# A change to a kernel

A Trainium2 kernel in raw Bass. Each change is traced through the code before it is run; then its result is given, and at the end why.

## The inputs

The reference program's inputs, by name, type and shape:

~~~text
L0_attn_x: float32 [1, 1024, 256]
L0_attn_Wqkv: float32 [256, 768]
L0_attn_bqkv: float32 [768]
L0_attn_Wo: float32 [256, 256]
L0_attn_bo: float32 [256]
L0_ffn_w_gate: float32 [256, 1024]
L0_ffn_w_up: float32 [256, 1024]
L0_ffn_w_down: float32 [1024, 256]
L1_attn_in_proj_w: float32 [1024, 256]
L1_attn_conv_w: float32 [512, 4]
L1_attn_conv_b: float32 [512]
L1_attn_x_proj_w: float32 [48, 512]
L1_attn_dt_proj_w: float32 [512, 16]
L1_attn_dt_proj_b: float32 [512]
L1_attn_A_log: float32 [512, 16]
L1_attn_D: float32 [512]
L1_attn_out_proj_w: float32 [256, 512]
L1_ffn_gate_w: float32 [16, 256]
L1_ffn_w_gate_up: float32 [16, 256, 352]
L1_ffn_w_down: float32 [16, 176, 256]
L1_ffn_shared_gate_up: float32 [256, 704]
L1_ffn_shared_down: float32 [352, 256]
~~~

## The kernel

This version passes the check below. Parts that the changes do not touch are left out, as marked.

~~~python
from contextlib import ExitStack
import numpy as np
import concourse.bass as bass
from concourse import mybir
F32 = mybir.dt.float32
BF16 = mybir.dt.bfloat16
U32 = mybir.dt.uint32
ALU = mybir.AluOpType
ACT = mybir.ActivationFunctionType
AX = mybir.AxisListType
P = 128
T = 1024
NT = T // P
TH = 512
NH = T // TH
TPH = TH // P
D = 256
KD = D // P
HEADS = 16
HD = D // HEADS
HPT = HEADS // KD
G = 4
NG = HEADS // G
VC = 32
SPLIT = 3
KROWS = 6 * HD
KX = KROWS + SPLIT
EPS = 1e-5
FF = 1024
FB = FF // P
GS = 4
DI = 512
KI = DI // P
NS = 16
RANK = 16
BC = 2 * NS
XD = 3 * BC + RANK
TAPS = 4
E = 16
EI = 176
EH = EI // 2
SHARED = 2
EX = E + SHARED
DMA = 16
QK_ORDER = [(0, 0), (0, 1), (2, 0), (2, 1), (1, 0), (1, 1), (3, 0), (3, 1)]
UNITS = [(j, tt, h) for j in range(G) for tt in range(NT) for h in range(tt // TPH + 1)]
UNITS_BY = [0, 2, 5, 10, 16, 23, 31, 40, 48]
COLS = {"b_qk": (0, 4), "conv_w": (4, 20), "conv_b": (20, 24), "dt_b": (24, 28), "skip": (28, 32),
        "a_log": (32, 32 + KI * NS)}
NCOLS = 32 + KI * NS
def out_bank(tt):
    return 3 if tt < TPH else 2 + tt % 2
def build(nc, a, out, scratch):
    ctx = ExitStack()
    with ctx:
        def sb(name, shape, dt=F32):
            return ctx.enter_context(nc.sbuf_tensor(name, shape, dt))
        def sem(name):
            return ctx.enter_context(nc.semaphore(name))
        ps = ctx.enter_context(nc.psum_tensor("ps", [P, 8, TH], F32))
        psb = ps[:, :, :].rearrange("p b n -> p (b n)").bitcast(BF16).rearrange("p (b n) -> p b n", b=8)
        ident = sb("ident", [P, P])
        masks = sb("masks", [P, 2, P], BF16)
        identb, causal = masks[:, 0, :], masks[:, 1, :]
# ... lines 65 to 67 left out
        x_feat = sb("x_feat", [P, KD, T])
# ... lines 69 to 72 left out
        ARENA = 46500
        arena = sb("arena", [P, ARENA])
        at = [0]
        def take(words):
            lo = at[0]
            at[0] += words
            assert at[0] <= ARENA, at[0]
            return arena[:, lo:lo + words]
        def take_b(n):
            return take(n // 2).bitcast(BF16)
# ... lines 83 to 86 left out
        o_feat = take(NG * T).rearrange("p (g t) -> p g t", g=NG)
# ... lines 88 to 91 left out
        w_qkv = take(KD * 3 * D).rearrange("p (k n) -> p k n", k=KD)
        bias_vo = take(2 * D).rearrange("p (b n) -> p b n", b=2)
        b_q4 = take(KD)
        nmax = take(NH * NT * G).rearrange("p (h t j) -> p h t j", h=NH, t=NT)
        nmax_r = take(NT * G).rearrange("p (t j) -> p t j", t=NT)
        nmax_p = take_b(NT * SPLIT * G).rearrange("p (t c j) -> p t c j", t=NT, c=SPLIT)
        nmax_f = take_b(T)
        v_aug = take(NT * HEADS * VC).rearrange("p (s h c) -> p s h c", s=NT, h=HEADS)
        q_st = take_b(HEADS * T).rearrange("p (h t) -> p h t", h=HEADS)
        k_st = take_b(HEADS * T).rearrange("p (h t) -> p h t", h=HEADS)
        overlay = at[0]
        qk_full = take(8 * TH).rearrange("p (i t) -> p i t", i=8)
        qk_part = take_b(SPLIT * 4 * T).rearrange("p (c m t) -> p c m t", c=SPLIT, m=4)
        at[0] = overlay
        probs = take(8 * T).rearrange("p (b t) -> p b t", b=8)
# ... lines 107 to 123 left out
        RING = 3
# ... lines 125 to 168 left out
        parts_out = [sem(f"parts_out{i}") for i in range(4)]
        st_loaded = [sem(f"st_loaded{i}") for i in range(2)]
        nmax_loaded = [sem(f"nmax_loaded{i}") for i in range(NG)]
        stored = sem("stored")
        bias_ready = sem("bias_ready")
        qk_ready = sem("qk_ready")
        qk_taken = sem("qk_taken")
        qk_rest = sem("qk_rest")
        qk_mid = sem("qk_mid")
        parts_ready = sem("parts_ready")
        v_ready = sem("v_ready")
        v_taken = sem("v_taken")
        ones_ready = sem("ones_ready")
        max_ready = sem("max_ready")
        max_taken = sem("max_taken")
        nmax_parts = sem("nmax_parts")
        nmaxT_ready = sem("nmaxT_ready")
        nmax_feat = sem("nmax_feat")
        scores_ready = sem("scores_ready")
        probs_ready = sem("probs_ready")
        pv_done = sem("pv_done")
        o_taken = sem("o_taken")
# ... lines 191 to 256 left out
        block = ctx.enter_context(nc.Block())
        rq = scratch.rearrange("m c p t -> m (c p) t")
        @block.sync
        def _(sp):
            for k in range(KD):
                sp.dma_start(w_qkv[:, k, :], a["w_qkv"][:, k, :]).then_inc(ld_wqkv, DMA)
                sp.dma_start(x_feat[:, k, :], a["x_feat"][:, k, :]).then_inc(ld_x, DMA)
            sp.dma_start(cols[:, :], a["cols"]).then_inc(ld_small, DMA)
            sp.dma_start(bias_vo[:, :, :], a["bias_vo"]).then_inc(ld_small, DMA)
            sp.dma_start(masks[:, :, :], a["masks"].bitcast(BF16)).then_inc(ld_small, DMA)
            sp.dma_start(ident[:, :], a["ident"]).then_inc(ld_small, DMA)
            for pair in range(KD):
                for m, st in ((pair, q_st), (KD + pair, k_st)):
                    order = 2 * pair + (m >= KD)
                    sp.wait_ge(parts_ready, 2 * (order + 1))
                    sp.dma_start(scratch[m].rearrange("c p t -> p c t"), qk_part[:, :, m, :]).then_inc(parts_out[m], DMA)
                for m, st in ((pair, q_st), (KD + pair, k_st)):
                    sp.wait_ge(parts_out[m], DMA)
                    heads = slice(pair * HPT, (pair + 1) * HPT)
                    runs = [(0, 0, 3), (3, 0, 2), (5, 0, 1)] if m < KD else \
                        [(0, 0, 1), (1, 0, 1), (2, 0, 1), (3, 1, 1), (4, 1, 1), (5, 2, 1)]
                    for slot, c, n in runs:
                        src = scratch[m, c:c + n].rearrange("c (r h) t -> (c r) (h t)", h=HPT)
                        sp.dma_start(st[slot * HD:(slot + n) * HD, heads, :], src.rearrange("r (h t) -> r h t", h=HPT)).then_inc(st_loaded[pair], DMA)
            sp.dma_start(x_tok[:, :, :], a["x_tok"]).then_inc(ld_tok, DMA)
            sp.dma_start(w_o[:, :, :], a["w_o"]).then_inc(ld_wo, DMA)
            for g in range(NG):
                sp.wait_ge(nmax_feat, g + 1)
                for c in range(SPLIT):
                    sp.dma_start(q_st[KROWS + c:KROWS + c + 1, G * g:G * g + G, :], nmax_f[c * G:(c + 1) * G, :]).then_inc(nmax_loaded[g], DMA)
            sp.dma_start(w_g[:, :, :, :], a["w_g"]).then_inc(ld_ffw, DMA)
            sp.dma_start(w_u[:, :, :, :], a["w_u"]).then_inc(ld_ffw, DMA)
            sp.dma_start(w_d[:, :, :], a["w_d"]).then_inc(ld_ffw, DMA)
            sp.wait_ge(pv_done, NG * NT)
            sp.dma_start(w_in[:, :, :], a["w_in"]).then_inc(ld_mamba, DMA)
            sp.dma_start(w_xp[:, :, :], a["w_xp"]).then_inc(ld_mamba, DMA)
            sp.dma_start(w_dt[3 * BC:XD, :], a["w_dt"]).then_inc(ld_mamba, DMA)
            sp.dma_start(pick[0:3 * BC, :, :], a["pick"].bitcast(BF16)).then_inc(ld_mamba, DMA)
            sp.dma_start(w_out[:, :, :], a["w_out"]).then_inc(ld_mamba, DMA)
            sp.wait_ge(down_ready, NT)
            sp.dma_start(w_r[:, :, :], a["w_r"]).then_inc(ld_router, DMA)
            sp.dma_start(iota_e[:, :], a["iota_e"]).then_inc(ld_router, DMA)
            for e in range(EX):
                if e >= RING:
                    sp.wait_ge(edn_ready, (e - RING + 1) * NT)
                sp.dma_start(w_gu[:, e % RING, :, :], a["w_gu"][e]).then_inc(ld_expert[e % RING], DMA)
                sp.dma_start(w_dn[0:EH, e % RING, :, :], a["w_dn"][e]).then_inc(ld_expert[e % RING], DMA)
            for h in range(NH):
                sp.wait_ge(norm_ready, 3 * NT + (h + 1) * TPH)
                sp.dma_start(out[:, h * TPH:(h + 1) * TPH, :], x_tok[:, h * TPH:(h + 1) * TPH, :]).then_inc(stored, DMA)
            sp.wait_ge(stored, NH * DMA)
        @block.gpsimd
        def _(pool):
            nc.gpsimd.memset(v_aug[:, :, :, HD:VC], 1.0).then_inc(ones_ready, 1)
            pool.wait_ge(ones_ready, 1)
            nc.gpsimd.memset(k_st[KROWS:KX, :, :], 1.0).then_inc(ones_ready, 1)
            pool.wait_ge(ones_ready, 2)
            nc.gpsimd.memset(minus_half[:, :], -0.5).then_inc(ones_ready, 1)
            pool.wait_ge(ld_tok, DMA)
            pool.wait_ge(ld_small, 4 * DMA)
            nc.gpsimd.tensor_tensor(x_tok[:, :, :], x_tok[:, :, :],
                                    bias_vo[:, 1, :].unsqueeze(1).broadcast_to([P, NT, D]), ALU.add).then_inc(xb_ready, 1)
            def inverse_deviation(layer, h):
                n = layer * NH + h + 1
                tts = slice(h * TPH, (h + 1) * TPH)
                pool.wait_ge(stats_ready, n)
                nc.gpsimd.tensor_tensor(rstd[:, tts], mv[:, tts, 1], minus_half[:, tts], ALU.pow).then_inc(rstd_ready, 1)
            for layer in range(2):
                for h in range(NH):
                    inverse_deviation(layer, h)
            pool.wait_ge(kept_ready, NH * FB)
            pool.wait_ge(down_ready, NT)
            nc.gpsimd.memset(x_in[:, :, 0:TAPS - 1], 0.0).then_inc(zero_ready, 1)
            nc.gpsimd.memset(combine[:, :, E:EX], 1.0).then_inc(zero_ready, 1)
            for i in range(NH * KI):
                h, k = divmod(i, KI)
                pool.wait_ge(dt_done, i + 1)
                nc.gpsimd.tensor_tensor(dtx[:, k, h * TH:(h + 1) * TH], dt_[:, k, h * TH:(h + 1) * TH],
                                        xa[:, k, h * TH:(h + 1) * TH], ALU.mult).then_inc(u_done, 1)
            pool.wait_ge(u_done, NH * KI)
            for i in range(NH * NS):
                h, n = divmod(i, NS)
                pool.wait_ge(b_copied, i + 1)
                if i >= 2:
                    pool.wait_ge(scanned, KI * (i - 1))
                nc.gpsimd.tensor_tensor(dBx[:, i % 2, :, :], dtx[:, :, h * TH:(h + 1) * TH],
                                        b_sb[:, i % 2, :].unsqueeze(1).broadcast_to([P, KI, TH]),
                                        ALU.mult).then_inc(dBx_ready, 1)
                if i == NS + 6:
                    inverse_deviation(2, 0)
            inverse_deviation(2, 1)
            pool.wait_ge(y_acc, NH * NS)
            nc.gpsimd.memset(zeros[0:1, :], 0.0).then_inc(zero_ready, 1)
            for h in range(NH):
                inverse_deviation(3, h)
        @block.tensor
        def _(pe):
            pe.wait_ge(ld_wqkv, KD * DMA)
            pe.wait_ge(ld_x, KD * DMA)
            for i, (m, h) in enumerate(QK_ORDER):
                for k in range(KD):
                    mm = nc.tensor.matmul(ps[:, i, :], w_qkv[:, k, m * P:(m + 1) * P],
                                          x_feat[:, k, h * TH:(h + 1) * TH], start=(k == 0), stop=(k == KD - 1))
                mm.then_inc(qk_ready, 1)
            for tt in range(NT):
                pe.wait_ge(qk_taken, tt + 1)
                for k in range(KD):
                    mm = nc.tensor.matmul(ps[:, tt, 0:D], x_feat[:, k, tt * P:(tt + 1) * P],
                                          w_qkv[:, k, 2 * D:3 * D], start=(k == 0), stop=(k == KD - 1))
                mm.then_inc(v_ready, 1)
            def bank_free(n):
                if n < 2:
                    pe.wait_ge(v_taken, n + 1)
                    return
                g, u = divmod(n - 2, len(UNITS) + 1)
                if u == len(UNITS):
                    pe.wait_ge(nmax_feat, g + 1)
                else:
                    pe.wait_ge(max_taken, g * len(UNITS) + u + 1)
            def max_unit(g, u):
                n = g * (len(UNITS) + 1) + u
                j, tt, h = UNITS[u]
                bank_free(n)
                head, bank = G * g + j, n % 2
                w = min(TH, (tt + 1) * P - h * TH)
                diagonal = h == tt // TPH
                mm = nc.tensor.matmul(ps[:, bank, 0:w], q_st[0:KROWS, head, tt * P:(tt + 1) * P],
                                      k_st[0:KROWS, head, h * TH:h * TH + w], start=True, stop=not diagonal)
                if diagonal:
                    mm = nc.tensor.matmul(ps[:, bank, w - P:w], causal, identb, start=False, stop=True)
                mm.then_inc(max_ready, 1)
            def max_transposes(g):
                n = (g + 1) * (len(UNITS) + 1) - 1
                bank_free(n)
                pe.wait_ge(nmax_parts, g + 1)
                for tt in range(NT):
                    mm = nc.tensor.transpose(psb[0:SPLIT * G, n % 2, tt * P:(tt + 1) * P],
                                             nmax_p[:, tt, :, :].rearrange("p c j -> p (c j)"), identb)
                mm.then_inc(nmaxT_ready, 1)
            def score(g, st, j):
                n = (g * NT + st) * G + j
                if n >= 2:
                    pe.wait_ge(probs_ready, n - 1)
                else:
                    pe.wait_ge(v_taken, 2 * n + 4)
                head, b = G * g + j, 2 + 2 * (n % 2)
                for h in range(st // TPH, NH):
                    lo = max(st * P, h * TH)
                    diagonal = h == st // TPH
                    mm = nc.tensor.matmul(ps[:, b + h, lo - h * TH:TH], k_st[0:KX, head, st * P:(st + 1) * P],
                                          q_st[0:KX, head, lo:(h + 1) * TH], start=True, stop=not diagonal)
                    if diagonal:
                        mm = nc.tensor.matmul(ps[:, b + h, lo - h * TH:lo - h * TH + P], identb, causal,
                                              start=False, stop=True)
                mm.then_inc(scores_ready, 1)
            def values(g, st):
                r = g * NT + st
                pe.wait_ge(probs_ready, G * (r + 1))
                if st == 0 and g:
                    pe.wait_ge(o_taken, g)
                elif st == 0:
                    pe.wait_ge(v_taken, NT)
                for h in range(st // TPH, NH):
                    lo = max(st * P, h * TH)
                    for j in range(G):
                        mm = nc.tensor.matmul(ps[VC * j:VC * (j + 1), 6 + h, lo - h * TH:TH],
                                              v_aug[:, st, G * g + j, :],
                                              probs[:, (G * r + j) % 8, lo:(h + 1) * TH],
                                              start=(st == 0), stop=(st == TPH * (h + 1) - 1))
                mm.then_inc(pv_done, 1)
            pe.wait_ge(ones_ready, 3)
            pe.wait_ge(ld_small, 4 * DMA)
            pe.wait_ge(st_loaded[0], 9 * DMA)
            for u in range(len(UNITS)):
                max_unit(0, u)
            max_transposes(0)
            for g in range(NG):
                if g + 1 == NG // 2:
                    pe.wait_ge(st_loaded[1], 9 * DMA)
                pe.wait_ge(nmax_loaded[g], SPLIT * DMA)
                for st in range(NT):
                    for j in range(G):
                        score(g, st, j)
                        if g + 1 < NG:
                            lo, n = UNITS_BY[st], UNITS_BY[st + 1] - UNITS_BY[st]
                            for u in range(lo + j * n // G, lo + (j + 1) * n // G):
                                max_unit(g + 1, u)
                    if st or g:
                        values(*divmod(g * NT + st - 1, NT))
                if g + 1 < NG:
                    max_transposes(g + 1)
            values(NG - 1, NT - 1)
            def o_transposes(tt):
                if tt >= 2:
                    pe.wait_ge(o_norm, tt - 1)
                for g in range(NG):
                    mm = nc.tensor.transpose(ps[:, tt % 2, g * P:(g + 1) * P], o_feat[:, g, tt * P:(tt + 1) * P], ident[:, :])
                mm.then_inc(oT_ready, 1)
            def o_back(tt):
                pe.wait_ge(o_norm, tt + 1)
                if tt >= 2:
                    pe.wait_ge(onf_ready, tt - 1)
                for k in range(KD):
                    mm = nc.tensor.transpose(ps[:, 2 + tt % 2, k * P:(k + 1) * P], o_tok[:, tt % 2, k * P:(k + 1) * P], ident[:, :])
                mm.then_inc(oN_ready, 1)
# ... lines 462 to 479 left out
            pe.wait_ge(o_taken, NG)
# ... lines 481 to 542 left out
            def broadcast_b(i):
                h, n = divmod(i, NS)
                if i:
                    pe.wait_ge(b_copied, i)
                nc.tensor.matmul(ps[:, 0, :], pick[0:3 * BC, n, :], bc3[0:3 * BC, h * TH:(h + 1) * TH],
                                 start=True, stop=True).then_inc(b_ready, 1)
            def broadcast_c(i):
                h, n = divmod(i, NS)
                if i >= 2:
                    pe.wait_ge(cmul_done, i - 1)
                nc.tensor.matmul(ps[:, 1 + i % 2, :], pick[0:3 * BC, NS + n, :], bc3[0:3 * BC, h * TH:(h + 1) * TH],
                                 start=True, stop=True).then_inc(c_ready, 1)
# ... lines 555 to 562 left out
            def mamba_out(tt):
                pe.wait_ge(ym_ready, (tt // TPH + 1) * KI)
                pe.wait_ge(y_ready, 2 * NT + (tt if tt < TPH else tt - 1))
                for k in range(KI):
                    mm = nc.tensor.matmul(ps[:, out_bank(tt), 0:D], dtx[:, k, tt * P:(tt + 1) * P], w_out[:, k, :],
                                          start=(k == 0), stop=(k == KI - 1))
                mm.then_inc(mout_ready, 1)
# ... lines 570 to 611 left out
            def expert_transposes(n):
                pe.wait_ge(eh_ready, n + 1)
                if n >= 2:
                    pe.wait_ge(ef_ready, n - 1)
                for c in range(2):
                    mm = nc.tensor.transpose(ps[0:EH, 6 + n % 2, c * P:(c + 1) * P], e_h[:, n % 2, c * EH:(c + 1) * EH], ident[:, :])
                mm.then_inc(eT_ready, 1)
            def expert_down(n):
                e, tt = divmod(n, NT)
                pe.wait_ge(ef_ready, n + 1)
                for c in range(2):
                    mm = nc.tensor.matmul(ps[:, tt // 2, tt % 2 * D:(tt % 2 + 1) * D], e_f[0:EH, n % 2, c, :], w_dn[0:EH, e % RING, c, :],
                                          start=False, stop=(e == EX - 1 and c == 1 and tt % 2 == 1))
                mm.then_inc(edn_ready, 1)
# ... lines 626 to 633 left out
        def _(act):
            act.wait_ge(ld_small, 4 * DMA)
            act.wait_ge(bias_ready, 1)
            for i, (m, h) in enumerate(QK_ORDER):
                act.wait_ge(qk_ready, i + 1)
                bias = b_q4[:, m:m + 1] if m < KD else cols[:, m:m + 1]
                scale = HD ** -0.5 if m < KD else 1.0
                nc.scalar.activation(qk_full[:, i, :], ps[:, i, :], ACT.Identity, bias=bias, scale=scale)
                nc.scalar.activation(qk_part[:, 0, m, h * TH:(h + 1) * TH], ps[:, i, :], ACT.Identity,
                                     bias=bias, scale=scale).then_inc(qk_taken, 1)
            def evacuate(g):
                act.wait_ge(pv_done, NT * (g + 1))
                nc.scalar.activation(o_feat[:, g, :], ps[:, 6:8, :].rearrange("p b n -> p (b n)"),
                                     ACT.Copy).then_inc(o_taken, 1)
            for n in range(NG * NT * G):
                r, g = n // G, n // (G * NT)
                st = r % NT
                act.wait_ge(scores_ready, n + 1)
                if r >= 2:
                    act.wait_ge(pv_done, r - 1)
                elif n == 0:
                    act.wait_ge(parts_out[0], DMA)
                    act.wait_ge(parts_out[1], DMA)
                    act.wait_ge(parts_out[2], DMA)
                    act.wait_ge(parts_out[3], DMA)
                b = 2 + 2 * (n % 2)
                nc.scalar.activation(probs[:, n % 8, st * P:T],
                                     ps[:, b:b + 2, :].rearrange("p b n -> p (b n)")[:, st * P:T],
                                     ACT.Exp).then_inc(probs_ready, 1)
                if r % NT == 0 and n % G == G - 1 and g:
                    evacuate(g - 1)
            evacuate(NG - 1)
            for tt in range(NT):
# ... lines 667 to 669 left out
                nc.scalar.activation(o_nf[:, tt % 2, :, :], ps[:, 2 + tt % 2, 0:D].rearrange("p (k t) -> p k t", k=KD),
                                     ACT.Copy).then_inc(onf_ready, 1)
            def features(layer, h):
                act.wait_ge(xT_ready, layer * NH + h + 1)
                nc.scalar.activation(x_feat[:, :, h * TH:(h + 1) * TH], ps[:, 6:8, :], ACT.Copy).then_inc(feat_ready, 1)
            def magnitude(n):
                h, b = divmod(n, FB)
                q = n // GS % 2
                act.wait_ge(ffh_ready, n + 1)
                if n >= 2 * GS:
                    act.wait_ge(kept_ready, (n // GS - 1) * GS)
                nc.scalar.activation(ff_a[:, q, b % GS, :], ff_h[:, q, b % GS, :], ACT.Abs).then_inc(abs_ready, 1)
# ... lines 682 to 698 left out
            def act_x(h):
                t = slice(h * TH, (h + 1) * TH)
                for k in range(KI):
                    act.wait_ge(conv_done, h * KI + k + 1)
                    nc.scalar.activation(xa[:, k, t], xa[:, k, t], ACT.Silu).then_inc(xa_ready, 1)
# ... lines 704 to 729 left out
            def copy_b(i):
                act.wait_ge(b_ready, i + 1)
                if i >= 2:
                    act.wait_ge(dBx_ready, i - 1)
                nc.scalar.activation(b_sb[:, i % 2, :], ps[:, 0, :], ACT.Copy).then_inc(b_copied, 1)
# ... lines 735 to 762 left out
        def _(dve):
            done = [0]
            def link(ins):
                done[0] += 1
                ins.then_inc(vec_own, 1)
                dve.wait_ge(vec_own, done[0])
            dve.wait_ge(ld_small, 4 * DMA)
            nc.vector.tensor_scalar(b_q4[:, :], cols[:, 0:KD], HD ** -0.5, None, ALU.mult).then_inc(bias_ready, 1)
            for i, (m, h) in enumerate(QK_ORDER):
                t = slice(h * TH, (h + 1) * TH)
                dve.wait_ge(qk_taken, i + 1)
                link(nc.vector.tensor_tensor(qk_full[:, i, :], qk_full[:, i, :], qk_part[:, 0, m, t], ALU.subtract))
                link(nc.vector.tensor_copy(qk_part[:, 1, m, t], qk_full[:, i, :]))
                nc.vector.tensor_tensor(qk_part[:, 2, m, t], qk_full[:, i, :], qk_part[:, 1, m, t],
                                        ALU.subtract).then_inc(parts_ready, 1)
            for tt in range(NT):
                dve.wait_ge(v_ready, tt + 1)
                nc.vector.tensor_tensor(v_aug[:, tt, :, 0:HD], ps[:, tt, 0:D].rearrange("p (h d) -> p h d", h=HEADS),
                                        bias_vo[:, 0, :].rearrange("p (h d) -> p h d", h=HEADS),
                                        ALU.add).then_inc(v_taken, 1)
            for g in range(NG):
                for u, (j, tt, h) in enumerate(UNITS):
                    n = g * (len(UNITS) + 1) + u
                    w = min(TH, (tt + 1) * P - h * TH)
                    dve.wait_ge(max_ready, g * len(UNITS) + u + 1)
                    nc.vector.tensor_reduce(nmax[:, h, tt, j:j + 1], ps[:, n % 2, 0:w], AX.X, ALU.max,
                                            negate=True).then_inc(max_taken, 1)
                dve.wait_ge(max_taken, (g + 1) * len(UNITS))
                link(nc.vector.tensor_tensor(nmax[:, 0, TPH:, :], nmax[:, 0, TPH:, :], nmax[:, 1, TPH:, :], ALU.min))
                link(nc.vector.tensor_copy(nmax_p[:, :, 0, :], nmax[:, 0, :, :]))
                link(nc.vector.tensor_tensor(nmax_r[:, :, :], nmax[:, 0, :, :], nmax_p[:, :, 0, :], ALU.subtract))
                link(nc.vector.tensor_copy(nmax_p[:, :, 1, :], nmax_r[:, :, :]))
                nc.vector.tensor_tensor(nmax_p[:, :, 2, :], nmax_r[:, :, :], nmax_p[:, :, 1, :],
                                        ALU.subtract).then_inc(nmax_parts, 1)
                n = (g + 1) * (len(UNITS) + 1) - 1
                dve.wait_ge(nmaxT_ready, g + 1)
                if g:
                    dve.wait_ge(nmax_loaded[g - 1], SPLIT * DMA)
                nc.vector.tensor_copy(nmax_f[0:SPLIT * G, :], psb[0:SPLIT * G, n % 2, :]).then_inc(nmax_feat, 1)
            def add_residual(source, tt):
                nc.vector.tensor_tensor(y_tok[:, tt, :], source, x_tok[:, tt, :], ALU.add).then_inc(y_ready, 1)
            def statistics(layer, h):
                tts = range(h * TPH, (h + 1) * TPH)
                dve.wait_ge(y_ready, layer * NT + (h + 1) * TPH)
                for tt in tts:
                    last = nc.vector.bn_stats(stats[:, tt, :], y_tok[:, tt, :])
                link(last)
                for tt in tts:
                    last = nc.vector.bn_aggr(mv[:, tt, :], stats[:, tt, :])
                link(last)
                nc.vector.tensor_scalar(mv[:, h * TPH:(h + 1) * TPH, 1], mv[:, h * TPH:(h + 1) * TPH, 1], EPS, None,
                                        ALU.add).then_inc(stats_ready, 1)
            def normalise(layer, h):
                dve.wait_ge(rstd_ready, layer * NH + h + 1)
                for tt in range(h * TPH, (h + 1) * TPH):
                    nc.vector.tensor_scalar(x_tok[:, tt, :], y_tok[:, tt, :], mv[:, tt, 0:1], rstd[:, tt:tt + 1],
                                            ALU.subtract, ALU.mult).then_inc(norm_ready, 1)
# ... lines 820 to 990 left out
    tiles = lambda w: c(w.reshape(-1, P, w.shape[1]).transpose(1, 0, 2))
    x = f(v["L0_attn_x"])[0]
    order = np.arange(D).reshape(KD, HPT, HD).transpose(0, 2, 1).ravel()
    order = np.concatenate([order, D + order, 2 * D + np.arange(D)])
# ... lines 995 to 1013 left out
    half = lambda w, s: w[:, s * EI:(s + 1) * EI]
# ... lines 1015 to 1024 left out
        "x_feat": tiles(c(x.T)), "x_tok": tiles(x), "w_qkv": tiles(wqkv), "cols": cols,
# ... lines 1026 to 1029 left out
def launch_body(nc, args, out):
    scratch = nc.dram_tensor("scratch", [2 * KD, SPLIT, P, T], mybir.dt.bfloat16).ap()
    build(nc, args, out.rearrange("a (t p) d -> p (a t) d", p=P), scratch)
def kernel(**inputs):
    import concourse.bacc as _bacc
    from concourse import mybir as _mybir
    from concourse.bass_utils import run_bass_kernel_spmd as _run
    nc = _bacc.Bacc("TRN2", target_bir_lowering=False, num_devices=1)
    arrays, args = {}, {}
    for name, array in host_arrays(inputs).items():
        arrays["in_" + name] = array
        args[name] = nc.dram_tensor("in_" + name, array.shape, _mybir.dt.from_np(array.dtype), kind="ExternalInput").ap()
    out = nc.dram_tensor("out", (1, T, D), _mybir.dt.float32, kind="ExternalOutput").ap()
    launch_body(nc, args, out)
    r = _run(nc, [arrays], core_ids=[0])
    return r.results[0]["out"]
~~~

## The check

Each version is built for the chip and then run in the instruction-level simulator with its race detector on. The run must end, and the outputs must be finite and agree with the reference within bounds. A version can fail by a data race, a semaphore race, a deadlock, NaN or inf, wrong values, a read of memory that it has not written, or a refusal by the build. The simulator fills memory that was never written with NaN and refuses most reads of bytes that still belong to an earlier tile.

## Change 1, to the kernel above

~~~diff
--- before.py
+++ after.py
@@ -42,9 +42,41 @@
 SHARED = 2
 EX = E + SHARED
 DMA = 16
-QK_ORDER = [(0, 0), (0, 1), (2, 0), (2, 1), (1, 0), (1, 1), (3, 0), (3, 1)]
-UNITS = [(j, tt, h) for j in range(G) for tt in range(NT) for h in range(tt // TPH + 1)]
-UNITS_BY = [0, 2, 5, 10, 16, 23, 31, 40, 48]
+QK_ORDER = [(0, 0), (2, 0), (1, 0), (3, 0), (0, 1), (2, 1), (1, 1), (3, 1)]
+PHASES = [(h, g) for h in range(NH) for g in range(NG)]
+RB = 3
+def heads_of(w):
+    n = {P: 4, 2 * P: 2}.get(w, 1)
+    return [list(range(j, j + n)) for j in range(0, G, n)]
+def max_jobs(phase):
+    h, g = PHASES[phase]
+    tiles = [(h * TPH + i, half, TH if half < h else (i + 1) * P) for i in range(TPH) for half in range(h + 1)]
+    return [(phase, tt, half, w, js) for tt, half, w in tiles for js in heads_of(w)]
+def score_jobs(phase):
+    h, g = PHASES[phase]
+    tiles = [(st, min(TH, (h + 1) * TH - st * P)) for st in range((h + 1) * TPH)]
+    return [(phase, st, w, js) for st, w in tiles for js in heads_of(w)]
+def first_round(phase):
+    return sum((h + 1) * TPH for h, _ in PHASES[:phase])
+MAX = []
+for _phase in range(len(PHASES)):
+    MAX += max_jobs(_phase)
+_late = 4
+for _phase in range(len(PHASES)):
+    _last = max(i for i, m in enumerate(MAX) if m[0] == _phase and len(m) > 1)
+    MAX.insert(min(_last + _late, len(MAX)) if _phase < len(PHASES) - 1 else len(MAX), (_phase,))
+SCORES = [job for phase in range(len(PHASES)) for job in score_jobs(phase)]
+columns = lambda job: job[-2] * len(job[-1]) if len(job) > 1 else 0
+def max_jobs_before(score):
+    done = sum(columns(m) for m in SCORES[:score])
+    block = G * P
+    target = min(16 * block + done * 3 // 2, done + 34 * block)
+    n, seen = 0, 0
+    while n < len(MAX) and (seen < target or len(MAX[n]) == 1):
+        seen += columns(MAX[n])
+        n += 1
+    need = 1 + next(i for i, m in enumerate(MAX) if m == (SCORES[score][0],))
+    return max(n, need)
 COLS = {"b_qk": (0, 4), "conv_w": (4, 20), "conv_b": (20, 24), "dt_b": (24, 28), "skip": (28, 32),
         "a_log": (32, 32 + KI * NS)}
 NCOLS = 32 + KI * NS
@@ -93,17 +125,17 @@
         bias_vo = take(2 * D).rearrange("p (b n) -> p b n", b=2)
         b_q4 = take(KD)
         nmax = take(NH * NT * G).rearrange("p (h t j) -> p h t j", h=NH, t=NT)
-        nmax_r = take(NT * G).rearrange("p (t j) -> p t j", t=NT)
-        nmax_p = take_b(NT * SPLIT * G).rearrange("p (t c j) -> p t c j", t=NT, c=SPLIT)
-        nmax_f = take_b(T)
+        nmax_r = take(TPH * G).rearrange("p (t j) -> p t j", t=TPH)
+        nmax_p = take_b(2 * TPH * SPLIT * G).rearrange("p (b t c j) -> p b t c j", b=2, t=TPH, c=SPLIT)
+        nmax_f = take_b(2 * TH).rearrange("p (b t) -> p b t", b=2)
         v_aug = take(NT * HEADS * VC).rearrange("p (s h c) -> p s h c", s=NT, h=HEADS)
-        q_st = take_b(HEADS * T).rearrange("p (h t) -> p h t", h=HEADS)
-        k_st = take_b(HEADS * T).rearrange("p (h t) -> p h t", h=HEADS)
+        q_st = take_b(NH * HEADS * TH).rearrange("p (a h t) -> p a h t", a=NH, h=HEADS)
+        k_st = take_b(NH * HEADS * TH).rearrange("p (a h t) -> p a h t", a=NH, h=HEADS)
         overlay = at[0]
         qk_full = take(8 * TH).rearrange("p (i t) -> p i t", i=8)
         qk_part = take_b(SPLIT * 4 * T).rearrange("p (c m t) -> p c m t", c=SPLIT, m=4)
         at[0] = overlay
-        probs = take(8 * T).rearrange("p (b t) -> p b t", b=8)
+        probs = take(3 * G * TH).rearrange("p (b j t) -> p b j t", b=3, j=G)
         assert at[0] <= ARENA
         at[0] = after_attention
         ff_s = take(2 * TH).rearrange("p (b t) -> p b t", b=2)
@@ -166,9 +198,9 @@
         ld_small = sem("ld_small")
         ld_tok = sem("ld_tok")
         ld_wo = sem("ld_wo")
-        parts_out = [sem(f"parts_out{i}") for i in range(4)]
-        st_loaded = [sem(f"st_loaded{i}") for i in range(2)]
-        nmax_loaded = [sem(f"nmax_loaded{i}") for i in range(NG)]
+        parts_out = [sem(f"parts_out{i}") for i in range(len(QK_ORDER))]
+        st_loaded = [sem(f"st_loaded{i}") for i in range(NH * KD)]
+        nmax_loaded = [sem(f"nmax_loaded{i}") for i in range(len(PHASES))]
         stored = sem("stored")
         bias_ready = sem("bias_ready")
         qk_ready = sem("qk_ready")
@@ -255,7 +287,6 @@
         act_own = sem("act_own")
         ld_expert = [sem(f"ld_expert{i}") for i in range(RING)]
         block = ctx.enter_context(nc.Block())
-        rq = scratch.rearrange("m c p t -> m (c p) t")
         @block.sync
         def _(sp):
             for k in range(KD):
@@ -265,29 +296,36 @@
             sp.dma_start(bias_vo[:, :, :], a["bias_vo"]).then_inc(ld_small, DMA)
             sp.dma_start(masks[:, :, :], a["masks"].bitcast(BF16)).then_inc(ld_small, DMA)
             sp.dma_start(ident[:, :], a["ident"]).then_inc(ld_small, DMA)
-            for pair in range(KD):
-                for m, st in ((pair, q_st), (KD + pair, k_st)):
-                    order = 2 * pair + (m >= KD)
-                    sp.wait_ge(parts_ready, 2 * (order + 1))
-                    sp.dma_start(scratch[m].rearrange("c p t -> p c t"), qk_part[:, :, m, :]).then_inc(parts_out[m], DMA)
-                for m, st in ((pair, q_st), (KD + pair, k_st)):
-                    sp.wait_ge(parts_out[m], DMA)
-                    heads = slice(pair * HPT, (pair + 1) * HPT)
-                    runs = [(0, 0, 3), (3, 0, 2), (5, 0, 1)] if m < KD else \
-                        [(0, 0, 1), (1, 0, 1), (2, 0, 1), (3, 1, 1), (4, 1, 1), (5, 2, 1)]
-                    for slot, c, n in runs:
-                        src = scratch[m, c:c + n].rearrange("c (r h) t -> (c r) (h t)", h=HPT)
-                        sp.dma_start(st[slot * HD:(slot + n) * HD, heads, :], src.rearrange("r (h t) -> r h t", h=HPT)).then_inc(st_loaded[pair], DMA)
+            for chunk in range(NH * KD):
+                h, pair = divmod(chunk, KD)
+                for qk in range(2):
+                    i = 2 * chunk + qk
+                    m = QK_ORDER[i][0]
+                    sp.wait_ge(parts_ready, i + 1)
+                    sp.dma_start(scratch[i].rearrange("c p t -> p c t"), qk_part[:, :, m, h * TH:(h + 1) * TH]).then_inc(parts_out[i], DMA)
+                heads = slice(pair * HPT, (pair + 1) * HPT)
+                for qk, st in ((0, q_st), (1, k_st)):
+                    i = 2 * chunk + qk
+                    sp.wait_ge(parts_out[i], DMA)
+                    for slot, n in ((0, 3), (3, 2), (5, 1)):
+                        if qk == 0:
+                            src = scratch[i, 0:n].rearrange("c (r h) t -> (c r) (h t)", h=HPT)
+                        else:
+                            part = {0: 0, 3: 1, 5: 2}[slot]
+                            src = scratch[i, part:part + 1].rearrange("c (r h) t -> c r (h t)", h=HPT).broadcast_to([n, HD, HPT * TH])
+                        dst = st[slot * HD:(slot + n) * HD, h, heads, :]
+                        sp.dma_start(dst, src).then_inc(st_loaded[chunk], DMA)
             sp.dma_start(x_tok[:, :, :], a["x_tok"]).then_inc(ld_tok, DMA)
             sp.dma_start(w_o[:, :, :], a["w_o"]).then_inc(ld_wo, DMA)
-            for g in range(NG):
-                sp.wait_ge(nmax_feat, g + 1)
+            for phase, (h, g) in enumerate(PHASES):
+                sp.wait_ge(nmax_feat, phase + 1)
                 for c in range(SPLIT):
-                    sp.dma_start(q_st[KROWS + c:KROWS + c + 1, G * g:G * g + G, :], nmax_f[c * G:(c + 1) * G, :]).then_inc(nmax_loaded[g], DMA)
+                    sp.dma_start(q_st[KROWS + c:KROWS + c + 1, h, G * g:G * g + G, :],
+                                 nmax_f[c * G:(c + 1) * G, phase % 2, :]).then_inc(nmax_loaded[phase], DMA)
             sp.dma_start(w_g[:, :, :, :], a["w_g"]).then_inc(ld_ffw, DMA)
             sp.dma_start(w_u[:, :, :, :], a["w_u"]).then_inc(ld_ffw, DMA)
             sp.dma_start(w_d[:, :, :], a["w_d"]).then_inc(ld_ffw, DMA)
-            sp.wait_ge(pv_done, NG * NT)
+            sp.wait_ge(pv_done, first_round(len(PHASES)))
             sp.dma_start(w_in[:, :, :], a["w_in"]).then_inc(ld_mamba, DMA)
             sp.dma_start(w_xp[:, :, :], a["w_xp"]).then_inc(ld_mamba, DMA)
             sp.dma_start(w_dt[3 * BC:XD, :], a["w_dt"]).then_inc(ld_mamba, DMA)
@@ -309,7 +347,7 @@
         def _(pool):
             nc.gpsimd.memset(v_aug[:, :, :, HD:VC], 1.0).then_inc(ones_ready, 1)
             pool.wait_ge(ones_ready, 1)
-            nc.gpsimd.memset(k_st[KROWS:KX, :, :], 1.0).then_inc(ones_ready, 1)
+            nc.gpsimd.memset(k_st[KROWS:KX, :, :, :], 1.0).then_inc(ones_ready, 1)
             pool.wait_ge(ones_ready, 2)
             nc.gpsimd.memset(minus_half[:, :], -0.5).then_inc(ones_ready, 1)
             pool.wait_ge(ld_tok, DMA)
@@ -353,99 +391,91 @@
         def _(pe):
             pe.wait_ge(ld_wqkv, KD * DMA)
             pe.wait_ge(ld_x, KD * DMA)
-            for i, (m, h) in enumerate(QK_ORDER):
-                for k in range(KD):
-                    mm = nc.tensor.matmul(ps[:, i, :], w_qkv[:, k, m * P:(m + 1) * P],
-                                          x_feat[:, k, h * TH:(h + 1) * TH], start=(k == 0), stop=(k == KD - 1))
-                mm.then_inc(qk_ready, 1)
-            for tt in range(NT):
-                pe.wait_ge(qk_taken, tt + 1)
-                for k in range(KD):
-                    mm = nc.tensor.matmul(ps[:, tt, 0:D], x_feat[:, k, tt * P:(tt + 1) * P],
-                                          w_qkv[:, k, 2 * D:3 * D], start=(k == 0), stop=(k == KD - 1))
-                mm.then_inc(v_ready, 1)
-            def bank_free(n):
-                if n < 2:
-                    pe.wait_ge(v_taken, n + 1)
+            for h in range(NH):
+                for i in range(h * 2 * KD, (h + 1) * 2 * KD):
+                    m = QK_ORDER[i][0]
+                    for k in range(KD):
+                        mm = nc.tensor.matmul(ps[:, i, :], w_qkv[:, k, m * P:(m + 1) * P],
+                                              x_feat[:, k, h * TH:(h + 1) * TH], start=(k == 0), stop=(k == KD - 1))
+                    mm.then_inc(qk_ready, 1)
+                for tt in range(h * TPH, (h + 1) * TPH):
+                    pe.wait_ge(qk_taken, tt + 1)
+                    for k in range(KD):
+                        mm = nc.tensor.matmul(ps[:, tt, 0:D], x_feat[:, k, tt * P:(tt + 1) * P],
+                                              w_qkv[:, k, 2 * D:3 * D], start=(k == 0), stop=(k == KD - 1))
+                    mm.then_inc(v_ready, 1)
+            def max_entry(n):
+                if n >= RB:
+                    before = MAX[:n - RB + 1]
+                    if len(before[-1]) == 1:
+                        pe.wait_ge(nmax_feat, sum(len(m) == 1 for m in before))
+                    else:
+                        pe.wait_ge(max_taken, sum(len(m) > 1 for m in before))
+                bank = n % RB
+                if len(MAX[n]) == 1:
+                    phase = MAX[n][0]
+                    pe.wait_ge(nmax_parts, phase + 1)
+                    for i in range(TPH):
+                        mm = nc.tensor.transpose(psb[0:SPLIT * G, bank, i * P:(i + 1) * P],
+                                                 nmax_p[:, phase % 2, i, :, :].rearrange("p c j -> p (c j)"), identb)
+                    mm.then_inc(nmaxT_ready, 1)
                     return
-                g, u = divmod(n - 2, len(UNITS) + 1)
-                if u == len(UNITS):
-                    pe.wait_ge(nmax_feat, g + 1)
-                else:
-                    pe.wait_ge(max_taken, g * len(UNITS) + u + 1)
-            def max_unit(g, u):
-                n = g * (len(UNITS) + 1) + u
-                j, tt, h = UNITS[u]
-                bank_free(n)
-                head, bank = G * g + j, n % 2
-                w = min(TH, (tt + 1) * P - h * TH)
-                diagonal = h == tt // TPH
-                mm = nc.tensor.matmul(ps[:, bank, 0:w], q_st[0:KROWS, head, tt * P:(tt + 1) * P],
-                                      k_st[0:KROWS, head, h * TH:h * TH + w], start=True, stop=not diagonal)
-                if diagonal:
-                    mm = nc.tensor.matmul(ps[:, bank, w - P:w], causal, identb, start=False, stop=True)
+                phase, tt, half, w, js = MAX[n]
+                h, g = PHASES[phase]
+                if n == 0 or MAX[n - 1][0] != phase:
+                    pe.wait_ge(st_loaded[h * KD + g // 2], 6 * DMA)
+                for a_, j in enumerate(js):
+                    c = a_ * w
+                    head = G * g + j
+                    diagonal = half == h
+                    mm = nc.tensor.matmul(ps[:, bank, c:c + w], q_st[0:KROWS, h, head, (tt % TPH) * P:(tt % TPH + 1) * P],
+                                          k_st[0:KROWS, half, head, 0:w], start=True, stop=not diagonal)
+                    if diagonal:
+                        mm = nc.tensor.matmul(ps[:, bank, c + w - P:c + w], causal, identb, start=False, stop=True)
                 mm.then_inc(max_ready, 1)
-            def max_transposes(g):
-                n = (g + 1) * (len(UNITS) + 1) - 1
-                bank_free(n)
-                pe.wait_ge(nmax_parts, g + 1)
-                for tt in range(NT):
-                    mm = nc.tensor.transpose(psb[0:SPLIT * G, n % 2, tt * P:(tt + 1) * P],
-                                             nmax_p[:, tt, :, :].rearrange("p c j -> p (c j)"), identb)
-                mm.then_inc(nmaxT_ready, 1)
-            def score(g, st, j):
-                n = (g * NT + st) * G + j
-                if n >= 2:
-                    pe.wait_ge(probs_ready, n - 1)
-                else:
-                    pe.wait_ge(v_taken, 2 * n + 4)
-                head, b = G * g + j, 2 + 2 * (n % 2)
-                for h in range(st // TPH, NH):
-                    lo = max(st * P, h * TH)
-                    diagonal = h == st // TPH
-                    mm = nc.tensor.matmul(ps[:, b + h, lo - h * TH:TH], k_st[0:KX, head, st * P:(st + 1) * P],
-                                          q_st[0:KX, head, lo:(h + 1) * TH], start=True, stop=not diagonal)
+            def score(n):
+                phase, st, w, js = SCORES[n]
+                h, g = PHASES[phase]
+                if n >= RB:
+                    pe.wait_ge(probs_ready, n - RB + 1)
+                if n == 0 or SCORES[n - 1][0] != phase:
+                    pe.wait_ge(nmax_loaded[phase], SPLIT * DMA)
+                for a_, j in enumerate(js):
+                    c = a_ * w
+                    head = G * g + j
+                    diagonal = st // TPH == h
+                    mm = nc.tensor.matmul(ps[:, RB + n % RB, c:c + w], k_st[0:KX, st // TPH, head, (st % TPH) * P:(st % TPH + 1) * P],
+                                          q_st[0:KX, h, head, TH - w:TH], start=True, stop=not diagonal)
                     if diagonal:
-                        mm = nc.tensor.matmul(ps[:, b + h, lo - h * TH:lo - h * TH + P], identb, causal,
-                                              start=False, stop=True)
+                        mm = nc.tensor.matmul(ps[:, RB + n % RB, c:c + P], identb, causal, start=False, stop=True)
                 mm.then_inc(scores_ready, 1)
-            def values(g, st):
-                r = g * NT + st
-                pe.wait_ge(probs_ready, G * (r + 1))
-                if st == 0 and g:
-                    pe.wait_ge(o_taken, g)
-                elif st == 0:
-                    pe.wait_ge(v_taken, NT)
-                for h in range(st // TPH, NH):
-                    lo = max(st * P, h * TH)
-                    for j in range(G):
-                        mm = nc.tensor.matmul(ps[VC * j:VC * (j + 1), 6 + h, lo - h * TH:TH],
-                                              v_aug[:, st, G * g + j, :],
-                                              probs[:, (G * r + j) % 8, lo:(h + 1) * TH],
-                                              start=(st == 0), stop=(st == TPH * (h + 1) - 1))
+            def values(phase, st):
+                h, g = PHASES[phase]
+                r = first_round(phase) + st
+                pe.wait_ge(probs_ready, 1 + max(i for i, s in enumerate(SCORES) if s[:2] == (phase, st)))
+                if st == 0 and phase >= 2:
+                    pe.wait_ge(o_taken, phase - 1)
+                w = min(TH, (h + 1) * TH - st * P)
+                for j in range(G):
+                    mm = nc.tensor.matmul(ps[VC * j:VC * (j + 1), 6 + phase % 2, TH - w:TH], v_aug[:, st, G * g + j, :],
+                                          probs[:, r % 3, j, 0:w], start=(st == 0), stop=(st == (h + 1) * TPH - 1))
                 mm.then_inc(pv_done, 1)
             pe.wait_ge(ones_ready, 3)
             pe.wait_ge(ld_small, 4 * DMA)
-            pe.wait_ge(st_loaded[0], 9 * DMA)
-            for u in range(len(UNITS)):
-                max_unit(0, u)
-            max_transposes(0)
-            for g in range(NG):
-                if g + 1 == NG // 2:
-                    pe.wait_ge(st_loaded[1], 9 * DMA)
-                pe.wait_ge(nmax_loaded[g], SPLIT * DMA)
-                for st in range(NT):
-                    for j in range(G):
-                        score(g, st, j)
-                        if g + 1 < NG:
-                            lo, n = UNITS_BY[st], UNITS_BY[st + 1] - UNITS_BY[st]
-                            for u in range(lo + j * n // G, lo + (j + 1) * n // G):
-                                max_unit(g + 1, u)
-                    if st or g:
-                        values(*divmod(g * NT + st - 1, NT))
-                if g + 1 < NG:
-                    max_transposes(g + 1)
-            values(NG - 1, NT - 1)
+            pe.wait_ge(v_taken, NT)
+            issued = 0
+            last = None
+            for n, job in enumerate(SCORES):
+                while issued < max_jobs_before(n):
+                    max_entry(issued)
+                    issued += 1
+                if last and job[:2] != last and (n == 0 or SCORES[n - 1][:2] != last):
+                    values(*last)
+                    last = None
+                score(n)
+                if n + 1 == len(SCORES) or SCORES[n + 1][:2] != job[:2]:
+                    last = job[:2]
+            values(*last)
             def o_transposes(tt):
                 if tt >= 2:
                     pe.wait_ge(o_norm, tt - 1)
@@ -477,7 +507,7 @@
                         mm = nc.tensor.transpose(ps[:, 6 + k, c:c + P], x_tok[:, tt, k * P:(k + 1) * P], ident[:, :])
                 mm.then_inc(xT_ready, 1)
             pe.wait_ge(ld_wo, DMA)
-            pe.wait_ge(o_taken, NG)
+            pe.wait_ge(o_taken, len(PHASES))
             for i in range(NT + 2):
                 if i < NT:
                     o_transposes(i)
@@ -641,28 +671,23 @@
                 nc.scalar.activation(qk_full[:, i, :], ps[:, i, :], ACT.Identity, bias=bias, scale=scale)
                 nc.scalar.activation(qk_part[:, 0, m, h * TH:(h + 1) * TH], ps[:, i, :], ACT.Identity,
                                      bias=bias, scale=scale).then_inc(qk_taken, 1)
-            def evacuate(g):
-                act.wait_ge(pv_done, NT * (g + 1))
-                nc.scalar.activation(o_feat[:, g, :], ps[:, 6:8, :].rearrange("p b n -> p (b n)"),
-                                     ACT.Copy).then_inc(o_taken, 1)
-            for n in range(NG * NT * G):
-                r, g = n // G, n // (G * NT)
-                st = r % NT
+            def evacuate(phase):
+                h, g = PHASES[phase]
+                act.wait_ge(pv_done, first_round(phase + 1))
+                nc.scalar.activation(o_feat[:, g, h * TH:(h + 1) * TH], ps[:, 6 + phase % 2, :], ACT.Copy).then_inc(o_taken, 1)
+            for n, (phase, st, w, js) in enumerate(SCORES):
+                r = first_round(phase) + st
                 act.wait_ge(scores_ready, n + 1)
-                if r >= 2:
-                    act.wait_ge(pv_done, r - 1)
+                if r >= 3:
+                    act.wait_ge(pv_done, r - 2)
                 elif n == 0:
-                    act.wait_ge(parts_out[0], DMA)
-                    act.wait_ge(parts_out[1], DMA)
-                    act.wait_ge(parts_out[2], DMA)
-                    act.wait_ge(parts_out[3], DMA)
-                b = 2 + 2 * (n % 2)
-                nc.scalar.activation(probs[:, n % 8, st * P:T],
-                                     ps[:, b:b + 2, :].rearrange("p b n -> p (b n)")[:, st * P:T],
-                                     ACT.Exp).then_inc(probs_ready, 1)
-                if r % NT == 0 and n % G == G - 1 and g:
-                    evacuate(g - 1)
-            evacuate(NG - 1)
+                    for sent in parts_out:
+                        act.wait_ge(sent, DMA)
+                nc.scalar.activation(probs[:, r % 3, js[0]:js[-1] + 1, 0:w],
+                                     ps[:, RB + n % RB, 0:w * len(js)].rearrange("p (j t) -> p j t", t=w), ACT.Exp).then_inc(probs_ready, 1)
+                if phase and st == 2 and SCORES[n + 1][1] != 2:
+                    evacuate(phase - 1)
+            evacuate(len(PHASES) - 1)
             for tt in range(NT):
                 act.wait_ge(oN_ready, tt + 1)
                 if tt >= 2:
@@ -780,25 +805,36 @@
                 nc.vector.tensor_tensor(v_aug[:, tt, :, 0:HD], ps[:, tt, 0:D].rearrange("p (h d) -> p h d", h=HEADS),
                                         bias_vo[:, 0, :].rearrange("p (h d) -> p h d", h=HEADS),
                                         ALU.add).then_inc(v_taken, 1)
-            for g in range(NG):
-                for u, (j, tt, h) in enumerate(UNITS):
-                    n = g * (len(UNITS) + 1) + u
-                    w = min(TH, (tt + 1) * P - h * TH)
-                    dve.wait_ge(max_ready, g * len(UNITS) + u + 1)
-                    nc.vector.tensor_reduce(nmax[:, h, tt, j:j + 1], ps[:, n % 2, 0:w], AX.X, ALU.max,
-                                            negate=True).then_inc(max_taken, 1)
-                dve.wait_ge(max_taken, (g + 1) * len(UNITS))
-                link(nc.vector.tensor_tensor(nmax[:, 0, TPH:, :], nmax[:, 0, TPH:, :], nmax[:, 1, TPH:, :], ALU.min))
-                link(nc.vector.tensor_copy(nmax_p[:, :, 0, :], nmax[:, 0, :, :]))
-                link(nc.vector.tensor_tensor(nmax_r[:, :, :], nmax[:, 0, :, :], nmax_p[:, :, 0, :], ALU.subtract))
-                link(nc.vector.tensor_copy(nmax_p[:, :, 1, :], nmax_r[:, :, :]))
-                nc.vector.tensor_tensor(nmax_p[:, :, 2, :], nmax_r[:, :, :], nmax_p[:, :, 1, :],
-                                        ALU.subtract).then_inc(nmax_parts, 1)
-                n = (g + 1) * (len(UNITS) + 1) - 1
-                dve.wait_ge(nmaxT_ready, g + 1)
-                if g:
-                    dve.wait_ge(nmax_loaded[g - 1], SPLIT * DMA)
-                nc.vector.tensor_copy(nmax_f[0:SPLIT * G, :], psb[0:SPLIT * G, n % 2, :]).then_inc(nmax_feat, 1)
+            taken = [0, 0]
+            for n, entry in enumerate(MAX):
+                phase = entry[0]
+                h, g = PHASES[phase]
+                if len(entry) == 1:
+                    dve.wait_ge(nmaxT_ready, phase + 1)
+                    if phase >= 2:
+                        dve.wait_ge(nmax_loaded[phase - 2], SPLIT * DMA)
+                    nc.vector.tensor_copy(nmax_f[0:SPLIT * G, phase % 2, :], psb[0:SPLIT * G, n % RB, 0:TH]).then_inc(nmax_feat, 1)
+                    continue
+                _, tt, half, w, js = entry
+                taken[0] += 1
+                dve.wait_ge(max_ready, taken[0])
+                nc.vector.tensor_reduce(nmax[:, half, tt, js[0]:js[-1] + 1],
+                                        ps[:, n % RB, 0:w * len(js)].rearrange("p (j t) -> p j t", t=w), AX.X, ALU.max,
+                                        negate=True).then_inc(max_taken, 1)
+                if taken[0] == sum(len(max_jobs(q)) for q in range(phase + 1)):
+                    dve.wait_ge(max_taken, taken[0])
+                    tts = slice(h * TPH, (h + 1) * TPH)
+                    if h:
+                        link(nc.vector.tensor_tensor(nmax[:, 0, tts, :], nmax[:, 0, tts, :], nmax[:, 1, tts, :], ALU.min))
+                    if phase >= 2:
+                        dve.wait_ge(nmaxT_ready, phase - 1)
+                    parts = nmax_p[:, phase % 2, :, :, :]
+                    link(nc.vector.tensor_copy(parts[:, :, 0, :], nmax[:, 0, tts, :]))
+                    link(nc.vector.tensor_tensor(nmax_r[:, :, :], nmax[:, 0, tts, :], parts[:, :, 0, :], ALU.subtract))
+                    link(nc.vector.tensor_copy(parts[:, :, 1, :], nmax_r[:, :, :]))
+                    nc.vector.tensor_tensor(parts[:, :, 2, :], nmax_r[:, :, :], parts[:, :, 1, :],
+                                            ALU.subtract).then_inc(nmax_parts, 1)
+                    dve.wait_ge(nmax_parts, phase + 1)
             def add_residual(source, tt):
                 nc.vector.tensor_tensor(y_tok[:, tt, :], source, x_tok[:, tt, :], ALU.add).then_inc(y_ready, 1)
             def statistics(layer, h):
@@ -1028,7 +1064,7 @@
         "ident": np.eye(P, dtype=np.float32),
     }
 def launch_body(nc, args, out):
-    scratch = nc.dram_tensor("scratch", [2 * KD, SPLIT, P, T], mybir.dt.bfloat16).ap()
+    scratch = nc.dram_tensor("scratch", [len(QK_ORDER), SPLIT, P, TH], mybir.dt.bfloat16).ap()
     build(nc, args, out.rearrange("a (t p) d -> p (a t) d", p=P), scratch)
 def kernel(**inputs):
     import concourse.bacc as _bacc
~~~

### Trace

1. Hunks in order.
- Constants: `QK_ORDER` is reordered. `UNITS` gives way to `PHASES` (8), `RB = 3`, `MAX`, `SCORES` and `max_jobs_before`.
- SBUF: `nmax_r`, `nmax_p` and `nmax_f` become double halves, `q_st`/`k_st` get a half axis, and `probs` becomes 3 slots of [4, 512].
- Semaphores: 8 `parts_out`, 4 `st_loaded`, 8 `nmax_loaded`.
- SP: chunked scratch traffic, a broadcast source for k, nmax rows per phase.
- GpSimd: the memset view of `k_st`.
- PE: QK/V interleaved by half, `max_entry` on banks 0-2, `score` on banks 3-5, `values` on banks 6-7, and a new issue loop.
- ACT: `probs` slot `r % 3`, evacuation per phase.
- DVE: a loop over `MAX`. Host: the scratch shape.

2. Space. `nmax_p` has 2·4·3·4 = 96 bf16, as before (8·3·4). `nmax_f` is 1024 bf16 both times, and `q_st` and `k_st` are 2·16·512 = 16384 both times. `probs` falls from 8192 to 6144 words, under the 10240-word overlay of `qk_full` plus `qk_part`. Nothing grows.

3. QK and V banks. For h=0, i=0..3 fill banks 0..3, then V tt=0..3 reuses them after `qk_taken` tt+1. For h=1, i=4..7 fill untouched banks 4..7, then V tt=4..7 follows `qk_taken` 5..8. `pe.wait_ge(v_taken, NT)` then frees all eight banks before any max or score. Closed.

4. Staging. Does the SP read `qk_part` early? With `parts_ready` i+1, DVE has finished item i, and m is `QK_ORDER[i][0]`. Chunk 0 is i=0,1 with m=0,2; chunk 1 is i=2,3 with m=1,3; all have h=0. This agrees with `h, pair = divmod(chunk, KD)`. Each read of scratch[i] waits for `parts_out[i]` 16, the full completion count that the Trainium skill's "DMA: Bandwidth & Descriptors" page asks for. Three DMAs for q and three for k give 6·16, the number in `st_loaded[...], 6 * DMA`.

5. Are the unequal DMA shapes a risk? The q source is [48, 4096] against a destination of [48, 8, 512]. The k source is [3, 16, 4096] against the same. Element counts agree, 196608 each. The printed nmax DMA of the passing version pairs [1, 4, 1024] with [4, 1024], so the builder does not require equal shapes. A source may repeat. For k, slots 0-2 hold part 0, slots 3-4 part 1, slot 5 part 2, as in the old runs.

6. Overlay. ACT at n=0 waits for all 8 `parts_out`, which follow `parts_ready` 8 and so DVE's last read of `qk_full`. `probs` may then be written.

7. Max ring. Entry n waits for entry n-3 through `max_taken` or `nmax_feat`, counted over `MAX[:n - RB + 1]`. DVE walks the same list. The transpose entry waits for `nmax_parts`, incremented after the phase's last reduce, which lies earlier in `MAX`. `nmax_f[phase % 2]` is rewritten after `nmax_loaded[phase - 2]`, and `nmax_p` after `nmaxT_ready` phase-1. `need` makes PE issue the transpose before the phase's first score. No cycle here. Several heads in one bank each start and finish in turn, so a later start clears only bits of groups already complete.

8. Score list. For h=0: st=0 has w=512, 4 jobs; st=1 has w=384, 4 jobs (`heads_of` default 1); st=2 has w=256, 2 jobs; st=3 has w=128, one job with four heads. Eleven jobs per phase: phase 0 is n=0..10, phase 1 is 11..21, phase 2 is 22..32, phase 3 begins at 33. Score bank 3+n%3 waits for `probs_ready` n-2, closing its reuse.

9. Does every round get its `values`? The loop runs `if last and job[:2] != last and (n == 0 or SCORES[n - 1][:2] != last)`, so `values(last)` comes at the second job of the following round.
- n=3 sets last=(0,0); n=4 has SCORES[3] equal to last, no call; n=5 calls values(0,0).
- n=7 sets last=(0,1); n=9 calls values(0,1).
- n=9 sets last=(0,2). At n=10, job (0,3), SCORES[9] is (0,2), equal to last: no call. Then `score(10)`, and since SCORES[11] is (1,0), `last = job[:2]` makes last=(0,3).

values(0,2) is never issued. The one-job round overwrites the pending one.

10. Count `pv_done` as PE issues: (0,0)→1, (0,1)→2, (0,3)→3 before score 12, (1,0)→4 before score 16, (1,1)→5 before score 20, (1,3)→6 before score 23, (2,0)→7 before score 27, (2,1)→8 before score 31, then (2,3)→9 before score 34.

11. ACT waits `pv_done` ≥ r-2.
- Phase 0: r=3 needs 1, met.
- Phase 1, r=4..7: needs 2, 3, 4, 5. r=6 starts at n=19 with 4 reached before score 16; r=7 is n=21 with 5 reached before score 20. `evacuate(0)` after n=20 needs 4. Met.
- Phase 2: r=8 (n=22) needs 6. values(1,3) waits only for `probs_ready` 22, that is jobs 0..21, so it runs. r=9 (n=26) needs 7; values(2,0) waits for 26, and `o_taken` 1 exists. r=10 (n=30) needs 8; values(2,1) waits for 30. `evacuate(1)` needs 8. Met.
- r=11 (n=32), round (2,3): needs 9.

12. Who gives the ninth? Only values(2,3), whose first line is `probs_ready` ≥ 1+32 = 33. Thirty-three increments need ACT's Exp of n=32, which stands behind `pv_done` ≥ 9. PE passes score 33 (`probs_ready` 31) and stops at values(2,3). ACT stands at n=32. Neither can move.

13. Does something fail earlier? The missing calls only make `pv_done` waits stricter: at r=6, count 4 means values(1,0) is finished, beyond the slot-0 reader r=3. `evacuate(0)` at 4 comes after values(0,3), and values(2,0) waits for `o_taken` 1 before bank 6 is restarted. No race appears from the shortage. The sums would lack st=2, yet they never reach an output.

14. Weighing. The dropped value product would give wrong numbers, but the circular wait between PE and ACT in phase 2 comes first and holds on every schedule. Other new accesses closed on printed lines. The forecast is a deadlock.

Verdict before the run: it deadlocks (chance of passing: 2 in 100).

### Result

The version deadlocked.

~~~text
DeadlockException: Deadlock detected!
simulate(): machine quiescent with 49 timeline(s) still parked — deadlock:
  core 0 I-127: parked on SemWait { wait: SyncWait { sync_type: semaphore, id: 139, ant_name: Some("nmax_feat"), wait_mode: sem_ge_imm, wait_value: Some(5), wait_reg: None }, receive_overhead_ns: 0 }
  core 0 I-221: parked on SemWait { wait: SyncWait { sync_type: semaphore, id: 155, ant_name: Some("stats_ready"), wait_mode: sem_ge_imm, wait_value: Some(1), wait_reg: None }, receive_overhead_ns: 35 }
  core 0 I-3988: parked on SemWait { wait: SyncWait { sync_type: semaphore, id: 142, ant_name: Some("pv_done"), wait_mode: sem_ge_imm, wait_value: Some(9), wait_reg: None }, receive_overhead_ns: 8 }
  core 0 I-5959: parked on SemWait { wait: SyncWait { sync_type: semaphore, id: 135, ant_name: Some("max_ready"), wait_mode: sem_ge_imm, wait_value: Some(69), wait_reg: None }, receive_overhead_ns: 7 }
[cut]
~~~

## Trying a fix

Step 9 found this fault, and steps 11 and 12 predicted the stall. I-3988 parks on `pv_done` 9, ACT's wait for r=11. PE's own wait is not among the printed lines, which are cut. The pending `last` must be issued before `last = job[:2]` overwrites it.

~~~diff
--- before.py
+++ after.py
@@ -475,4 +475,6 @@
                 score(n)
                 if n + 1 == len(SCORES) or SCORES[n + 1][:2] != job[:2]:
+                    if last:
+                        values(*last)
                     last = job[:2]
             values(*last)
~~~

Rounds of several jobs have cleared `last` by their end, so the new call fires only for one-job rounds: `values(0, 2)` after `score(10)`, for instance. Its `probs_ready` 10 needs jobs 0 to 9 only, already issued. Order stays by round, and `pv_done` reaches 4·4 + 4·8 = 48, the count that SP and `evacuate(7)` await. The remaining risk is a fault in phases 4 to 7, which the stopped run did not finish; their banks and counts look closed. Chance of passing: 88 in 100.

The patched version passed the check.

The pass confirms the lost call as the fault and shows that phases 4 to 7, which the forecast left open, also run through in the simulator. Phase 3 was open as well, since the stopped run had not passed job 32, the last of phase 2; it too runs through. The patched version was not run on a chip. The patch cures: every round gets its `values`, in order, and one job of the next round still comes first, so neither overlap nor any part of the change is given up.

## Why change 1 failed

The rule is the code's own counting: one `values`, and so one `pv_done` increment, per round, because ACT counts rounds by r. The old kernel kept it: `if st or g` skipped only the first step, and the last round was called after the loop. Each engine has its own instruction stream and synchronises through semaphores, so a chip would hang too (not run).

The trace in hindsight. Steps 9 to 12 decided it: recounted, their job numbers and counts hold, and the message agrees. Step 1 is false in "`nmax_r`, `nmax_p` and `nmax_f` become double halves": `nmax_r` becomes one half, `take(TPH * G)`, 16 words instead of 32; nothing rests on it. The st=2 products that step 13 found missing are issued in the patched version. Its pass also supports, in the simulator, the DMA shapes of step 5 and the max ring of step 7. No deciding step rested on left-out lines.

To carry over. Where a software-pipelined issue loop defers one pending item to a later job, run it over the shortest group (here a round of one job) and count its semaphore increments against the consumer's waits.
